# Vision transformer forward pass with recurrent-style attention and routed expert layers

A Trainium2 kernel in raw Bass, and a series of changes to it. Each change is traced through the code, then its result is given.

The kernel is written as one program per engine: sync issues the loads, the tensor engine does the matmuls and transposes into the eight banks of `ps`, and the scalar, vector and GPSIMD engines evacuate, normalise and mask. Every cross-engine order is a named semaphore, and `PER` with `wait_tile` turns a per-tile count into a running total. The attention part walks `NT` = 9 tiles, forming Gram matrices in `GRAM_BANK` that the scalar engine copies into `grams` for the GPSIMD masks and the vector engine scales into `nt`. The last expert part walks `E1 + NOV` windows in `up`, `silu`, the gating product, `down` and `result`, with the last `NOV` = 8 windows taking their weights from the two slots of `ov1`.

## The inputs

The reference program's inputs, by name, type and shape:

~~~text
x: float32 [32, 3, 96, 96]
L0_tok_W_main: float32 [64, 768]
L0_tok_b_main: float32 [64]
L0_tok_W_sx: float32 [16, 768]
L0_tok_b_sx: float32 [16]
L0_tok_W_sy: float32 [16, 768]
L0_tok_b_sy: float32 [16]
L0_tok_ln_g: float32 [128]
L0_tok_ln_b: float32 [128]
L0_attn_ke_w1: float32 [128, 128]
L0_attn_ke_b1: float32 [128]
L0_attn_ke_w2: float32 [128, 64]
L0_attn_ke_b2: float32 [64]
L0_attn_qe_w1: float32 [128, 128]
L0_attn_qe_b1: float32 [128]
L0_attn_qe_w2: float32 [128, 64]
L0_attn_qe_b2: float32 [64]
L0_attn_amp_w: float32 [128, 64]
L0_attn_amp_b: float32 [64]
L0_attn_v_w: float32 [128, 128]
L0_attn_v_b: float32 [128]
L0_attn_ln_g: float32 [128]
L0_attn_ln_b: float32 [128]
L0_attn_out_w: float32 [128, 128]
L0_attn_out_b: float32 [128]
L0_ffn_gamma: float32 [128]
L0_ffn_beta: float32 [128]
L0_ffn_Wd: float32 [64, 128, 128]
L0_ffn_spline_bases: float32 [64, 128, 16]
L0_ffn_spline_slopes: float32 [64, 128, 16]
L0_ffn_Wu: float32 [64, 128, 128]
L0_ffn_scale: float32 [64]
L1_attn_W_qkvb: float32 [1544, 128]
L1_attn_W_o: float32 [128, 512]
L1_attn_ln_g: float32 [128]
L1_attn_ln_b: float32 [128]
L1_ffn_gate_w: float32 [8, 128]
L1_ffn_w1: float32 [8, 512, 128]
L1_ffn_w2: float32 [8, 128, 512]
L1_ffn_w3: float32 [8, 512, 128]
L1_ffn_sw1: float32 [512, 128]
L1_ffn_sw2: float32 [128, 512]
~~~

## The kernel

This version passes the check below. Parts that the changes do not touch are left out, as marked.

~~~python
from contextlib import ExitStack
import concourse.bass as bass
from concourse import mybir
from concourse.alu_op_type import AluOpType as ALU
F32 = mybir.dt.float32
BF16 = mybir.dt.bfloat16
I32 = mybir.dt.int32
U8 = mybir.dt.uint8
ACT = mybir.ActivationFunctionType
X = mybir.AxisListType.X
D = 128
NIMG, NPATCH = 32, 36
TI = 11
PI = 3 * NPATCH
NI = TI * PI
NT = 9
N = NT * 128
IMG = 12 * 12
KF = 96
NBLK = (NIMG + 1) * IMG
CH = 396
EPS = 1e-5
# ... lines 23 to 25 left out
GRID = 16
NH, HD = 8, 64
INNER = 512
NOV = NT - 1
GRP = 4
TILES4 = [(0, 4), (4, 8), (8, 11)]
TILES9 = [(0, 4), (4, 8), (8, 9)]
CONST = [("ident", 128), ("maskimg", PI), ("maskN", 128), ("maskC", 128), ("maskS", 128), ("triS", 128), ("triI", 128),
         ("slot", N), ("tile_end", 8), ("expert1", E0), ("invnorm", 1), ("sin_scale", 1), ("sin_bias", 1), ("kcol", 1), ("k128", 1),
         ("slotcol", NT), ("keybias", E0), ("prefer", E1), ("one", 1)]
ROWS = ["tok_g", "tok_b", "v_b", "out_b", "l1_g", "l1_b"]
COLS = ["tok_bias", "ke_b1", "qe_b1", "ke_b2", "qe_b2", "amp_b", "ln_g", "ln_b", "gamma", "beta"]
def places():
    at, o = {}, 0
    for n, w in CONST:
# ... lines 41 to 43 left out
CAT, NCONST = places()
def vit_kernel(nc, A, out, stop=99, dbg=None):
    with ExitStack() as ctx:
        def sb(name, shape, dt=F32):
            return ctx.enter_context(nc.sbuf_tensor(name, shape, dt))
        cst = sb("cst", [128, NCONST])
        C = {n: cst[:, a:b] for n, (a, b) in CAT.items()}
        rows = sb("rows", [128, len(ROWS) * 128])
        R = {n: rows[:, i * 128:(i + 1) * 128] for i, n in enumerate(ROWS)}
# ... lines 53 to 70 left out
        B = [sb(f"B{i}", [128, NI if i < 4 else N + 128]) for i in range(6)]
        HA = sb("HA", [128, TI, 128])
        HB = sb("HB", [128, TI, 128])
# ... lines 74 to 100 left out
        def heads(t):
            return t[:, 0:NH * 128].rearrange("p (h f) -> p h f", h=NH)
# ... lines 103 to 123 left out
        gg = regA[:, 5632:6656].rearrange("p (u i) -> p u i", u=2)
        ov1 = regW[:, 13312:16384].rearrange("p (u w i) -> p u w i", u=2, w=3)
        ps = ctx.enter_context(nc.psum_tensor("ps", [128, 4096], F32))
        def bank(b, n=512, p=128):
            return ps[0:p, b * 512:b * 512 + n]
        S = {}
        def sems(*names):
            for n in names:
                S[n] = ctx.enter_context(nc.semaphore(n))
        sems("in_const", "in_tok", "in_blocks0", "in_blocks1", "in_blocks2", "in_wd", "in_wu", "in_att", "in_tab", "in_qkv", "in_ffn", "in_ffn2", "stored")
        sems("dve_step", "act_step", "pool_step", "consts_made", "pads_zero", "var_ready", "rstd_ready")
        sems("tok_ps", "tok_own", "tok_used", "h0_ready", "job_ps", "job_used", "z0_ready", "phase_held", "kq_ready", "score_ready",
             "retr_ready", "h1_ready", "h1b_ready", "z1_ready", "dve_h1b", "tab_rest", "y_final", "sgT_ready", "sig_ready", "key_ps", "key_used")
        sems("oh_ready", "rank_ps", "cnt_ready", "start_ps", "route_cols", "rows_ps", "pair_cols", "pairs_ps", "pairs_ready",
             "perm_made", "perm_used", "sorted_ps", "sorted_ready", "win_ps", "win_copied", "ov0_ready", "yT_ps",
             "accs_copied", "hn_ready", "posrow_ready")
        sems("tab_split", "tab_ps", "tab_used", "mask_ready", "mask_used", "hs_ready", "h2_ready", "h2T_ready", "rows_used")
        sems("qk_ps", "v_ps", "relu_done", "vb_done", "prod_done", "ft_ps", "ft_done", "gram_ps", "nt_done", "gram_used", "beta_ps", "beta_done", "xT_ps", "xT_done",
             "n_ps", "n_done", "w_done", "n2_ps", "n2_done", "a_ps", "a_done", "n4_done", "x_ps", "x8_done", "e_ps", "m_ps", "m_done", "masks_done", "grams_copied", "e_done",
             "d_done", "t_ps", "o_ps", "o_done", "ot_ps", "ot_done", "y_ps", "y_done", "l1_step", "rv_done", "scales_done")
        sems("h3_ready", "h3T_ready", "gate_ps", "s1_ps", "s1_used", "sh_ps", "up_ps", "silu_done", "up_used", "g_done",
             "y1_ps", "y1_copied", "ov1_ready", "ffn_wd_used", "h3T_ps", "top_ready", "wtop_exp", "es_copied")
        block = ctx.enter_context(nc.Block())
        count = {}
        WG = (E0 + NOV) // GRP
        def window_starts(eng, a, n):
            return nc.values_load_multi_w_load_instructions(
                offs[0:1, a:a + n], engines=[eng.engine], min_val=0, max_val=N,
                skip_runtime_bounds_check_because="slots, from counts of the N tokens, or N for the padding")[1]
        def late_weights(eng, a, n, top):
            return nc.values_load_multi_w_load_instructions(
                ovx[0:1, a:a + n], engines=[eng.engine], min_val=0, max_val=top,
                skip_runtime_bounds_check_because="an expert's number times its width, zero for unused windows")[1]
        def post(ins, name):
            ins.then_inc(S[name], 1)
            count[name] = count.get(name, 0) + 1
        def done(eng, ins, name):
            post(ins, name)
            eng.wait_ge(S[name], count[name])
        J = {}
# ... lines 164 to 167 left out
        def job_bank(n):
            return ((n + 6) % 8) * 512
        PER = dict(qk_ps=1, v_ps=1, relu_done=1, vb_done=1, prod_done=1, ft_ps=8, ft_done=8, gram_ps=4,
                   nt_done=4, grams_copied=4, masks_done=4, n_ps=2, n_done=2, w_done=2, n2_ps=2, n2_done=2, a_ps=2, a_done=2,
                   n4_done=2, x_ps=2, x8_done=2, m_ps=2, m_done=2, e_ps=2, e_done=2, t_ps=6, d_done=6, o_ps=2, o_done=2, ot_ps=1,
                   ot_done=1, y_ps=1, y_done=1, rv_done=1, scales_done=1)
        QK_BANK, V_BANK = 5, 7
        FT_BANK = [5, 6, 7, 6, 7, 6, 7, 6]
        GRAM_BANK = [5, 5, 5, 7]
        N_BANK, N2_BANK, A_BANK, X_BANK = [1, 3], [(2, 4), (0, 1)], [(3, 2), (4, 0)], [1, 3]
        M_BANK, E_BANK, T_BANK, O_BANK, OT_BANK, Y_BANK = [2, 4], [0, 1], [3, 2, 4, 0, 1, 3], [2, 4], 1, 0
        def wait_tile(eng, j):
            return lambda name, c: eng.wait_ge(S[name], j * PER[name] + c)
        @block.sync
        def _(sp):
            def load(dst, src, name):
                sp.dma_start(dst, src).then_inc(S[name], 16)
            load(tokw[:], A["tokw"], "in_tok")
            for c in range(3):
                a, b = 11 * IMG * c, 11 * IMG * (c + 1)
                load(blocks[:, :, a:b], A["blocks"][:, :, a:b], f"in_blocks{c}")
            load(rows[:], A["rows"].partition_broadcast(128), "in_const")
            load(cst[:], A["consts"], "in_const")
            load(cols[:], A["cols"], "in_const")
            load(scale_row[:], A["scale"].partition_broadcast(128), "in_const")
            load(attw[:], A["attw"], "in_att")
            load(wd, A["wd"], "in_wd")
            load(wu, A["wu"], "in_wu")
            load(qkvw[:], A["qkvw"], "in_qkv")
            load(wo[:], A["wo"], "in_qkv")
            load(gate[:], A["gate"], "in_qkv")
            sp.wait_ge(S["tok_ps"], 3)
            load(tab[0:E0, :], A["tab"], "in_tab")
            load(tab[E0:128, :], A["tab"], "in_tab")
            if stop > 3:
                sp.wait_ge(S["win_ps"], 2 * WG)
                for dst, n in ((w1, "w1"), (sw1, "sw1"), (sw2, "sw2")):
                    load(dst, A[n], "in_ffn")
                sp.wait_ge(S["y_done"], NT - 1)
                sp.wait_ge(S["v_ps"], NT)
                sp.wait_ge(S["masks_done"], 4 * NT)
                load(w3, A["w3"], "in_ffn2")
                load(w2, A["w2"], "in_ffn2")
            if stop < 5:
                for n, v in (("in_wd", 16), ("in_wu", 16), ("in_att", 16), ("in_tab", 32), ("in_qkv", 48)):
                    sp.wait_ge(S[n], v)
            if stop == 1:
                sp.wait_ge(S["h0_ready"], 1)
                sp.dma_start(dbg[0:PI, :], HA[0:PI, :, :].rearrange("p a b -> p (a b)")).then_inc(S["stored"], 16)
            elif stop == 2:
                sp.wait_ge(S["h1b_ready"], 3)
                sp.dma_start(dbg[:, 0:N], HB[:, 0:NT, :].rearrange("p a b -> p (a b)")).then_inc(S["stored"], 16)
            elif stop == 3:
                sp.wait_ge(S["h2_ready"], 1)
                sp.dma_start(dbg[:, 0:N], HA[:, 0:NT, :].rearrange("p a b -> p (a b)")).then_inc(S["stored"], 16)
            elif stop == 4:
                sp.wait_ge(S["h3_ready"], 1)
                sp.dma_start(dbg[:, 0:N], HB[:, 0:NT, :].rearrange("p a b -> p (a b)")).then_inc(S["stored"], 16)
            else:
                sp.wait_ge(S["y_final"], 1)
                sp.dma_start(out, HA[:, 0:NT, :]).then_inc(S["stored"], 16)
            sp.wait_ge(S["stored"], 16)
        @block.tensor
        def _(pe):
            I = C["ident"]
# ... lines 233 to 247 left out
            def job(n):
                if n >= 8:
                    pe.wait_ge(S["job_used"], n - 7)
                return job_bank(n)
            def tiles_T(what, src, p, groups, w):
                for g, (a, b) in enumerate(groups):
                    o = job(J[what] + g)
                    for t in range(a, b):
# ... lines 256 to 262 left out
            def att_w(i):
                return attw[:, i * 128:(i + 1) * 128]
            pe.wait_ge(S["in_const"], 64)
            pe.wait_ge(S["tok_used"], 3)
            for g, (a, b) in enumerate(TILES4):
                o = job(J["tokT"] + g)
                for t in range(a, b):
# ... lines 270 to 336 left out
            def route(E, r, dup):
                pe.wait_ge(S["oh_ready"], r + 1)
                for j in range(NT):
                    for i in range(j + 1):
                        nc.tensor.matmul(ps[:, j * E:(j + 1) * E], trib[:] if i == j else oneb[:], oh[:, i, 0, 0:E],
                                         start=(i == 0), stop=(i == j))
                M = dup * E
                for i in range(NT):
                    last = nc.tensor.matmul(ps[0:M, 1024:1025], oh[:, i, 0:dup, 0:E], oneb[:, 0:1],
                                            start=(i == 0), stop=(i == NT - 1))
                post(last, "rank_ps")
                pe.wait_ge(S["cnt_ready"], r + 1)
                cnt = small[0:E, 0:1]
                tri = C["triS"][0:E, 0:E]
                for d in range(dup):
                    nc.tensor.matmul(ps[d * E:d * E + E, 1536:1537], tri, cnt, start=True, stop=True)
                post(nc.tensor.matmul(ps[:, 2048:2048 + E], cnt.to_broadcast([E, 128]), tri, start=True, stop=True), "start_ps")
                pe.wait_ge(S["route_cols"], r + 1)
                o = 2560
                late, late128, last_slot = small[0:E, 3:4], small[0:E, 4:5], small[0:E, 5:6]
                nc.tensor.matmul(ps[0:NOV, o:o + E], late.to_broadcast([E, NOV]), C["triI"][0:E, 0:E], start=True, stop=True)
                nc.tensor.matmul(ps[0:NOV, o + 64:o + 64 + E], late.to_broadcast([E, NOV]), tri, start=True, stop=True)
                nc.tensor.matmul(ps[0:NOV, o + 128:o + 128 + E], last_slot.to_broadcast([E, NOV]), I[0:E, 0:E], start=True, stop=False)
                post(nc.tensor.matmul(ps[0:NOV, o + 128:o + 128 + E], late128.to_broadcast([E, NOV]), tri, start=False, stop=True), "rows_ps")
                pe.wait_ge(S["pair_cols"], r + 1)
                for c in range(2):
                    last = nc.tensor.matmul(ps[0:1, 3072 + c * 128:3072 + c * 128 + NOV], small[0:NOV, 9 + c:10 + c], I[0:NOV, 0:NOV],
                                            start=True, stop=True)
                post(last, "pairs_ps")
                pe.wait_ge(S["pairs_ready"], r + 1)
                for j in range(NT):
                    last = nc.tensor.matmul(ps[:, 1536 + j * 128:1536 + (j + 1) * 128], pos[:, j:j + 1].to_broadcast([128, 128]),
                                            I, start=True, stop=True)
                post(last, "rows_ps")
# ... lines 371 to 380 left out
            def zero_acc():
                for b, (s, e) in enumerate(TILES9):
                    nc.tensor.matmul(bank(5 + b, (e - s) * 128), zb[:, 0:128], zb[:, 0:(e - s) * 128], start=True, stop=False,
                                     skip_group_check=True)
# ... lines 385 to 394 left out
            def expert_windows(w, late, p):
                for g in range(WG):
                    at = window_starts(pe, g * GRP, GRP)
                    if g >= 4 or p > 0:
                        pe.wait_ge(S["win_copied"], (p * WG + g - 3) * GRP)
                    if g * GRP == E0:
                        pe.wait_ge(S["ov0_ready"], p + 1)
                    for i in range(GRP):
                        e = g * GRP + i
                        wt = w[:, e * 128:(e + 1) * 128] if e < E0 else late[:, (e - E0) * 128:(e - E0 + 1) * 128]
                        o = (g % 4) * 512 + i * 128
                        last = nc.tensor.matmul(ps[:, o:o + 128], wt, B[4][:, bass.ds(at[i], 128)], start=True, stop=True)
                    post(last, "win_ps")
            def columns_to_rows(r):
                for t in range(NT):
                    last = nc.tensor.transpose(ps[:, 1536 + t * 128:1536 + (t + 1) * 128], B[5][:, t * 128:(t + 1) * 128], I)
                post(last, "yT_ps")
# ... lines 412 to 438 left out
            pe.wait_ge(S["accs_copied"], 1)
            unsort(HA, 0)
            if stop == 3:
                return
            def mm(o, lhsT, rhs, n=128):
                return nc.tensor.matmul(ps[:, o:o + n], lhsT, rhs, start=True, stop=True)
            def per_half(h, head):
                for i in range(4):
                    last = head(4 * h + i, i)
                return last
            def gram_bank_free(j, q):
                wait_tile(pe, j)("nt_done", q + 1)
            def queries_keys(j):
                if j:
                    gram_bank_free(j - 1, 2)
                x = xT[:, j * 128:(j + 1) * 128]
                mm(QK_BANK * 512, x, qkvw[:, 0:512], 512)
                mm(QK_BANK * 512 + 512, x, qkvw[:, 512:1024], 512).then_inc(S["qk_ps"], 1)
            def values(j):
                if j:
                    gram_bank_free(j - 1, 3)
                mm(V_BANK * 512, xT[:, j * 128:(j + 1) * 128], qkvw[:, 1024:1536], 512).then_inc(S["v_ps"], 1)
            def features_T(j, h):
                w = wait_tile(pe, j)
                if h == 0:
# ... lines 464 to 468 left out
                for v in range(2):
                    for i, src in enumerate((8 + h, h)):
                        o = FT_BANK[h] * 512 + (v * 2 + i) * 128
                        last = nc.tensor.transpose(ps[:, o:o + 128], feat[:, v, src, :], I)
                last.then_inc(S["ft_ps"], 1)
            def gram(j, q):
                w = wait_tile(pe, j)
                w("ft_done", 2 * q + 2)
                if q in (1, 2):
                    gram_bank_free(j, q - 1)
                for i in range(2):
                    o = GRAM_BANK[q] * 512 + i * 256
                    for v in range(2):
                        last = nc.tensor.matmul(ps[:, o:o + 256], featT[:, 2 * q + i, v, 0:128], featT[:, 2 * q + i, v, :],
                                                start=(v == 0), stop=(v == 1))
                last.then_inc(S["gram_ps"], 1)
            def turn_n(j, h):
                wait_tile(pe, j)("nt_done", 2 * h + 2)
# ... lines 487 to 508 left out
            def below(j, h):
                w = wait_tile(pe, j)
                w("x8_done", h + 1)
                w("masks_done", 2 * h + 2)
                per_half(h, lambda hd, i: mm(M_BANK[h] * 512 + i * 128, ct[j % 2][:, hd, :], nn[:, hd, :])).then_inc(S["m_ps"], 1)
            def solve_first(j, h):
# ... lines 515 to 544 left out
            def both(piece, *args):
                for h in range(2):
                    piece(args[0], h, *args[1:])
# ... lines 548 to 594 left out
            for t in range(NT):
                last = nc.tensor.transpose(ps[:, t * 128:t * 128 + 128], HB[:, t, :], I)
            post(last, "h3T_ps")
            pe.wait_ge(S["h3T_ready"], 1)
            for t in range(NT):
                last = nc.tensor.matmul(ps[:, 1536 + t * E1:1536 + (t + 1) * E1], B[0][:, t * 128:(t + 1) * 128], gate[:],
                                        start=True, stop=True)
            post(last, "gate_ps")
            pe.wait_ge(S["in_ffn"], 48)
            n = 0
            for c in range(4):
# ... lines 606 to 611 left out
                    n += 1
            pe.wait_ge(S["s1_used"], 12)
            route(E1, 1, 1)
            sort(HB, 1)
            pe.wait_ge(S["in_ffn2"], 32)
            pe.wait_ge(S["sorted_ready"], 2)
            def up(k):
                if k % 4 == 0:
                    starts[:] = window_starts(pe, k, 4)
                if k >= 2:
                    pe.wait_ge(S["g_done"], k - 1)
                if k >= E1:
                    pe.wait_ge(S["ov1_ready"], k - E1 + 1)
                for v, w in enumerate((w1, w3)):
                    for c in range(4):
                        o = (k % 2) * 1024 + v * 512 + c * 128
                        wt = w[:, k * INNER + c * 128:k * INNER + (c + 1) * 128] if k < E1 else ov1[:, k % 2, v, c * 128:(c + 1) * 128]
                        last = nc.tensor.matmul(ps[:, o:o + 128], wt, B[4][:, bass.ds(starts[k % 4], 128)], start=True, stop=True)
                post(last, "up_ps")
            def down(k):
                pe.wait_ge(S["g_done"], k + 1)
                if k >= 2:
                    pe.wait_ge(S["y1_copied"], k - 1)
                for c in range(4):
                    wt = w2[:, k * INNER + c * 128:k * INNER + (c + 1) * 128] if k < E1 else ov1[:, k % 2, 2, c * 128:(c + 1) * 128]
                    last = nc.tensor.matmul(ps[:, 2048 + (k % 2) * 512:2176 + (k % 2) * 512], wt, gg[:, k % 2, c * 128:(c + 1) * 128],
                                            start=(c == 0), stop=(c == 3))
                post(last, "y1_ps")
            starts = []
            up(0)
            for k in range(1, E1 + NOV):
                up(k)
                down(k - 1)
            down(E1 + NOV - 1)
            pe.wait_ge(S["y1_copied"], E1 + NOV)
            columns_to_rows(1)
            for t in range(NT):
# ... lines 649 to 655 left out
        def _(act):
# ... lines 657 to 661 left out
            def consume(n):
                act.wait_ge(S["job_ps"], n + 1)
                return job_bank(n)
            def columns(what, dst, func, **kw):
                for g in range(3):
                    o = consume(J[what] + g)
                    post(nc.scalar.activation(dst[:, g * CH:(g + 1) * CH], ps[:, o:o + CH], func, **kw), "job_used")
            for g, (a, b) in enumerate(TILES4):
                o = consume(J["tokT"] + g)
                v = ps[0:PI, o:o + (b - a) * 128].rearrange("p (t q r e) -> p r t q e", q=4, r=2, e=16)
                nc.scalar.activation(HA[0:PI, a:b, 0:64].rearrange("p t (q e) -> p t q e", e=16), v[:, 1], ACT.Copy)
                post(nc.scalar.activation(HA[0:PI, a:b, 64:128].rearrange("p t (q e) -> p t q e", e=16), v[:, 0], ACT.Copy), "job_used")
            if stop == 1:
                return
            for g, (a, b) in enumerate(TILES4):
                o = consume(J["h0T"] + g)
                post(nc.scalar.activation(B[0][:, a * PI:b * PI], ps[:, o:o + (b - a) * PI], ACT.Copy), "job_used")
            columns("w1k", B[1], ACT.Gelu, bias=Cc["ke_b1"])
            columns("w1q", B[2], ACT.Gelu, bias=Cc["qe_b1"])
            columns("amp", B[5], ACT.Identity, bias=Cc["amp_b"])
            columns("w2k", B[3], ACT.Tanh, bias=Cc["ke_b2"])
            columns("w2q", B[4], ACT.Tanh, bias=Cc["qe_b2"])
            for g, (a, b) in enumerate(TILES4):
                o = consume(J["v"] + g)
                post(nc.scalar.activation(HB[0:PI, a:b, :], ps[0:PI, o:o + (b - a) * 128].rearrange("p (t d) -> p t d", d=128),
                                          ACT.Copy), "job_used")
            act.wait_ge(S["job_used"], J["v"] + 3)
            for i in range(2):
# ... lines 690 to 695 left out
            assert count["act_step"] == 7
            for g, (a, b) in enumerate(TILES4):
                o = consume(J["rnT"] + g)
                if g == 0:
# ... lines 700 to 723 left out
            def posrow(r):
                act.wait_ge(S["rows_ps"], 2 * r + 2)
                post(nc.scalar.activation(B[3][:, 0:N], ps[:, 1536:1536 + N], ACT.Copy), "posrow_ready")
# ... lines 727 to 734 left out
            def rows_out(r):
                act.wait_ge(S["yT_ps"], r + 1)
                post(nc.scalar.activation(HA[:, 0:NT, :], ps[:, 1536:1536 + N].rearrange("p (t d) -> p t d", d=128), ACT.Copy),
                     "accs_copied")
            posrow(0)
            act.wait_ge(S["perm_used"], 9)
            act.wait_ge(S["pairs_ready"], 1)
            post(nc.scalar.activation(B[4][:, 0:N].rearrange("p (g n) -> p g n", g=3),
                                      ps[:, 1536:3072].rearrange("p (g n) -> p g n", g=3)[:, :, 0:384], ACT.Identity,
# ... lines 744 to 760 left out
            def values(j):
# ... lines 762 to 765 left out
                nc.scalar.activation(vals, ps[:, V_BANK * 512:(V_BANK + 1) * 512].rearrange("p (h e) -> p h e", h=NH),
                                     ACT.Copy).then_inc(S["vb_done"], 1)
            def features_T(j, h):
                wait_tile(act, j)("ft_ps", h + 1)
                o = FT_BANK[h] * 512
                nc.scalar.activation(featT[:, h, :, :], ps[:, o:o + 512].rearrange("p (v f) -> p v f", v=2), ACT.Copy).then_inc(S["ft_done"], 1)
            def evac(dst, bank_, h):
                return nc.scalar.activation(dst[:, 4 * h:4 * h + 4, :], bank(bank_).rearrange("p (h f) -> p h f", h=4), ACT.Copy)
            act.wait_ge(S["xT_ps"], 1)
            nc.scalar.activation(xT, ps[:, 0:N], ACT.Copy).then_inc(S["xT_done"], 1)
            act.wait_ge(S["beta_ps"], 1)
            nc.scalar.activation(beta[:], bank(3, NT * NH).rearrange("p (t h) -> p t h", h=NH), ACT.Sigmoid).then_inc(S["beta_done"], 1)
            def copy_grams(j, q):
                w = wait_tile(act, j)
                w("gram_ps", q + 1)
                if q >= 2:
                    w("masks_done", q - 1)
                elif j:
                    wait_tile(act, j - 1)("masks_done", q + 3)
                nc.scalar.activation(grams[:, q % 2], bank(GRAM_BANK[q]).rearrange("p (h f) -> p h f", h=2), ACT.Copy).then_inc(S["grams_copied"], 1)
            relu_parts(0)
            values(0)
# ... lines 788 to 793 left out
            for j in range(NT):
# ... lines 795 to 811 left out
                for h in range(2):
                    w("e_ps", h + 1)
                    nc.scalar.activation(first[:, 4 * h:4 * h + 4, :], bank(E_BANK[h], 256).rearrange("p (h e) -> p h e", h=4),
                                         ACT.Copy).then_inc(S["e_done"], 1)
                if f < NT:
                    features_T(f, 2)
# ... lines 818 to 826 left out
                w("ot_ps", 1)
                nc.scalar.activation(outT, bank(OT_BANK), ACT.Copy).then_inc(S["ot_done"], 1)
                if f + 1 < NT:
                    relu_parts(f + 1)
            if stop == 4:
                return
            act.wait_ge(S["h3T_ps"], 1)
            post(nc.scalar.activation(B[0][:, 0:N], ps[:, 0:N], ACT.Copy), "h3T_ready")
            n = 0
            for c in range(4):
                for g in range(3):
                    act.wait_ge(S["s1_ps"], n + 1)
                    o = (6 + n % 2) * 512
                    post(nc.scalar.activation(gs[:, c * N + g * 384:c * N + (g + 1) * 384], ps[:, o:o + 384], ACT.Gelu), "s1_used")
                    n += 1
            act.wait_ge(S["top_ready"], 1)
            post(nc.scalar.activation(wtop[:], wtop[:], ACT.Exp), "wtop_exp")
            posrow(1)
            act.wait_ge(S["perm_used"], 27)
            post(nc.scalar.activation(B[4][:, 0:N].rearrange("p (g n) -> p g n", g=3),
                                      ps[:, 1536:3072].rearrange("p (g n) -> p g n", g=3)[:, :, 0:384], ACT.Copy), "sorted_ready")
            starts = []
            def silu(k):
                act.wait_ge(S["up_ps"], k + 1)
                if k >= 2:
                    act.wait_ge(S["g_done"], k - 1)
                post(nc.scalar.activation(sg[:, k % 2, :], ps[:, (k % 2) * 1024:(k % 2) * 1024 + 512], ACT.Silu), "silu_done")
            def result(k):
                if k % 4 == 0:
                    starts[:] = window_starts(act, k, 4)
                act.wait_ge(S["y1_ps"], k + 1)
                if k:
                    act.wait_ge(S["y1_copied"], k)
                post(nc.scalar.activation(B[5][:, bass.ds(starts[k % 4], 128)], ps[:, 2048 + (k % 2) * 512:2176 + (k % 2) * 512],
                                          ACT.Copy), "y1_copied")
            silu(0)
            for k in range(1, E1 + NOV):
                silu(k)
                result(k - 1)
            result(E1 + NOV - 1)
            rows_out(1)
        @block.gpsimd
        def _(pool):
            done(pool, nc.gpsimd.memset(mhalf[:], -0.5), "pool_step")
            nc.gpsimd.memset(zb[:], 0.0).then_inc(S["consts_made"], 1)
            nc.gpsimd.memset(oneb[:], 1.0).then_inc(S["consts_made"], 1)
            def inv_sqrt(n, p, t):
                pool.wait_ge(S["var_ready"], n)
                post(nc.gpsimd.tensor_tensor(rstd[0:p, 0:t], rstd[0:p, 0:t], mhalf[0:p, 0:t], ALU.pow), "rstd_ready")
            nc.gpsimd.memset(B[4][:, NI:], 0.0).then_inc(S["pads_zero"], 1)
            inv_sqrt(1, PI, TI)
            if stop == 1:
                return
            pool.wait_ge(S["in_tab"], 32)
            done(pool, nc.gpsimd.tensor_copy(tab_hi, tab), "pool_step")
            done(pool, nc.gpsimd.tensor_tensor(tab, tab, tab_hi, ALU.subtract), "pool_step")
            nc.gpsimd.tensor_copy(tab_hi[E0:128, :], tab[E0:128, :])
            done(pool, nc.gpsimd.tensor_copy(tab_lo, tab[0:E0, :]), "pool_step")
            done(pool, nc.gpsimd.tensor_tensor(tab_lo, tab[0:E0, :], tab_lo, ALU.subtract), "tab_split")
            inv_sqrt(2, PI, TI)
            inv_sqrt(3, PI, TI)
            if stop == 2:
                return
            inv_sqrt(4, 128, NT)
            pool.wait_ge(S["in_wd"], 16)
            pool.wait_ge(S["in_wu"], 16)
            pool.wait_ge(S["pairs_ready"], 1)
            at = late_weights(pool, 0, NOV, (E0 - 1) * 128)
            for w, dst in ((wd, ov_wd), (wu, ov_wu)):
                for i in range(NOV):
                    last = nc.gpsimd.tensor_copy(dst[:, i * 128:(i + 1) * 128], w[:, bass.ds(at[i], 128)])
                post(last, "ov0_ready")
            inv_sqrt(5, 128, NT)
            if stop == 3:
                return
            def one_minus_n(j, h):
                wait_tile(pool, j)("nt_done", 2 * h + 2)
                nc.gpsimd.tensor_tensor(ww[j % 2][:, 4 * h:4 * h + 4, :], C["ident"].unsqueeze(1).to_broadcast([128, 4, 128]),
                                        nt[j % 2][:, 4 * h:4 * h + 4, :], ALU.subtract).then_inc(S["w_done"], 1)
            def gram_masks(j, q):
                wait_tile(pool, j)("grams_copied", q + 1)
                two = slice(2 * q, 2 * q + 2)
                nc.gpsimd.tensor_tensor(ct[j % 2][:, two, :], grams[:, q % 2, :, 0:128],
                                        C["maskC"].unsqueeze(1).to_broadcast([128, 2, 128]), ALU.mult)
                nc.gpsimd.tensor_tensor(smm[j % 2][:, two, :], grams[:, q % 2, :, 128:256],
                                        C["maskS"].unsqueeze(1).to_broadcast([128, 2, 128]), ALU.mult).then_inc(S["masks_done"], 1)
            for j in range(NT):
                if j >= 2:
                    wait_tile(pool, j - 2)("o_ps", 2)
                gram_masks(j, 0)
                gram_masks(j, 1)
                one_minus_n(j, 0)
                gram_masks(j, 2)
                one_minus_n(j, 1)
                gram_masks(j, 3)
            inv_sqrt(6, 128, NT)
            inv_sqrt(7, 128, NT)
            if stop > 4:
                pool.wait_ge(S["in_ffn"], 48)
                pool.wait_ge(S["in_ffn2"], 32)
                pool.wait_ge(S["pairs_ready"], 2)
                at = late_weights(pool, 0, NOV, (E1 - 1) * INNER)
                for k in range(NOV):
                    if k >= 2:
                        pool.wait_ge(S["y1_ps"], E1 + k - 1)
                    for v, w in enumerate((w1, w3, w2)):
                        last = nc.gpsimd.tensor_copy(ov1[:, k % 2, v, :], w[:, bass.ds(at[k], INNER)])
                    post(last, "ov1_ready")
                inv_sqrt(8, 128, NT)
        @block.vector
        def _(dve):
            def step(ins):
                done(dve, ins, "dve_step")
            def norm(src, dst, p, t, n, stats_done=False):
                if not stats_done:
                    for i in range(t):
                        last = nc.vector.bn_stats(stats[0:p, i, :], src[0:p, i, :])
                    step(last)
                for i in range(t):
                    last = nc.vector.bn_aggr(mv[0:p, i, :], stats[0:p, i, :])
# ... lines 947 to 953 left out
            def over_tiles(row, p, t):
                return row[0:p, :].unsqueeze(1).to_broadcast([p, t, 128])
            def affine(buf, p, t, g, b, name):
                step(nc.vector.tensor_tensor(buf[0:p, 0:t, :], buf[0:p, 0:t, :], over_tiles(g, p, t), ALU.mult))
                done(dve, nc.vector.tensor_tensor(buf[0:p, 0:t, :], buf[0:p, 0:t, :], over_tiles(b, p, t), ALU.add), name)
# ... lines 959 to 993 left out
            done(dve, nc.vector.tensor_tensor(HB[0:PI, :, :], HB[0:PI, :, :], over_tiles(R["v_b"], PI, TI), ALU.add), "z0_ready")
            for g, (a, b) in enumerate(TILES4):
                n = J["score"] + g
                dve.wait_ge(S["job_ps"], n + 1)
# ... lines 998 to 1047 left out
            def route(E, r, dup, weight):
                M = dup * E
                dve.wait_ge(S["rank_ps"], r + 1)
                done(dve, nc.vector.tensor_copy(small[0:M, 0:1], ps[0:M, 1024:1025]), "cnt_ready")
                dve.wait_ge(S["start_ps"], r + 1)
                step(nc.vector.tensor_copy(small[0:M, 1:2], ps[0:M, 1536:1537]))
                step(nc.vector.tensor_tensor(small[0:M, 2:3], small[0:M, 1:2], small[0:M, 0:1], ALU.add))
                step(nc.vector.tensor_copy(srow[:, 0:E], ps[:, 2048:2048 + E]))
                step(nc.vector.tensor_tensor(rk[:, :, 0:E], ps[:, 0:NT * E].rearrange("p (t e) -> p t e", e=E),
                                             srow[:, 0:E].unsqueeze(1).to_broadcast([128, NT, E]), ALU.add))
                step(nc.vector.tensor_tensor(rk[:, :, 0:E], rk[:, :, 0:E], oh[:, :, 0, 0:E], ALU.mult))
                step(nc.vector.tensor_reduce(pos[:], rk[:, :, 0:E], X, ALU.add))
                step(nc.vector.tensor_scalar(k64[0:E, 0, 0:8], C["tile_end"][0:E, :], small[0:E, 0:1], None, ALU.is_lt, ALU.add,
                                             accum_out=small[0:E, 3:4]))
                step(nc.vector.tensor_scalar(small[0:E, 4:5], small[0:E, 3:4], 128.0, None, ALU.mult))
                step(nc.vector.tensor_scalar(small[0:E, 5:6], small[0:E, 2:3], -128.0, None, ALU.add))
                step(nc.vector.tensor_scalar(ohs[0:M, :], C["slot"][0:M, :], small[0:M, 1:2], None, ALU.is_ge))
                done(dve, nc.vector.scalar_tensor_tensor(ohs[0:M, :], C["slot"][0:M, :], small[0:M, 2:3], ohs[0:M, :],
                                                         ALU.is_lt, ALU.mult), "route_cols")
                dve.wait_ge(S["rows_ps"], 2 * r + 1)
                kc = C["kcol"][0:NOV, :]
                o = 2560
                in_k = k64[0:NOV, 0, 0:E]
                step(nc.vector.tensor_scalar(in_k, ps[0:NOV, o:o + E], kc, None, ALU.is_le))
                step(nc.vector.scalar_tensor_tensor(in_k, ps[0:NOV, o + 64:o + 64 + E], kc, in_k, ALU.is_le, ALU.subtract))
                step(nc.vector.scalar_tensor_tensor(k64[0:NOV, 1, 0:E], ps[0:NOV, o + 128:o + 128 + E], C["k128"][0:NOV, :], in_k,
                                                    ALU.subtract, ALU.mult, accum_out=small[0:NOV, 11:12]))
                step(nc.vector.scalar_tensor_tensor(k64[0:NOV, 2, 0:E], C["expert1"][0:NOV, 0:E], 1.0, in_k, ALU.mult, ALU.mult,
                                                    accum_out=small[0:NOV, 12:13]))
                step(nc.vector.tensor_scalar(small[0:NOV, 8:9], small[0:NOV, 12:13], 0.0, float(N), ALU.is_equal, ALU.mult))
                step(nc.vector.tensor_tensor(small[0:NOV, 10:11], small[0:NOV, 11:12], small[0:NOV, 8:9], ALU.add))
                step(nc.vector.tensor_scalar(small[0:NOV, 8:9], small[0:NOV, 12:13], 1.0, 0.0, ALU.subtract, ALU.max))
                done(dve, nc.vector.tensor_scalar(small[0:NOV, 9:10], small[0:NOV, 8:9], float(weight), None, ALU.mult), "pair_cols")
                dve.wait_ge(S["pairs_ps"], r + 1)
                nc.vector.tensor_copy(offs[0:1, 0:E], srow[0:1, 0:E])
                nc.vector.tensor_copy(offs[0:1, E:E + NOV], ps[0:1, 3200:3200 + NOV])
                done(dve, nc.vector.tensor_copy(ovx[0:1, :], ps[0:1, 3072:3072 + NOV]), "pairs_ready")
            def perm_to(r):
                for j in range(NT):
                    n = r * 18 + j
                    if n >= 2:
                        dve.wait_ge(S["perm_used"], n - 1)
                    post(nc.vector.tensor_scalar(B[1 + j % 2][:, 0:N], C["slot"], pos[:, j:j + 1], None, ALU.is_equal), "perm_made")
# ... lines 1091 to 1139 left out
            def per_head(v, h, n):
                return v[:, 4 * h:4 * h + 4].unsqueeze(2).to_broadcast([128, 4, n])
# ... lines 1142 to 1151 left out
                return nc.vector.tensor_reduce(sums[:] if v == 0 else srow[:, 0:16], feat[:, v], X, ALU.add, apply_absolute_value=True)
            def head_scales(j):
                hsc = hscs[:, j % 2]
                own(nc.vector.tensor_tensor(sums[:], sums[:], srow[:, 0:16], ALU.add))
                sq, sk = sums[:, 0:8], sums[:, 8:16]
                own(nc.vector.reciprocal(hsc[:, 1, :], sk))
                own(nc.vector.tensor_tensor(hsc[:, 2, :], hsc[:, 1, :], hsc[:, 1, :], ALU.mult))
                nc.vector.tensor_scalar(hsc[:, 3, :], sq, 8.0 * EPS, None, ALU.mult)
                own(nc.vector.tensor_tensor(hsc[:, 2, :], hsc[:, 2, :], beta[:, j, :], ALU.mult))
                wait_tile(dve, j)("vb_done", 1)
                nc.vector.tensor_tensor(rhs_v[j % 2], vals, sk.unsqueeze(2).to_broadcast([128, NH, 64]), ALU.mult).then_inc(S["rv_done"], 1)
            def gram(j, q):
                wait_tile(dve, j)("grams_copied", q + 1)
                g = bank(GRAM_BANK[q]).rearrange("p (h f) -> p h f", h=2)
                for i in range(2):
                    hd = 2 * q + i
                    last = nc.vector.scalar_tensor_tensor(nt[j % 2][:, hd, :], g[:, i, 0:128], hscs[:, j % 2, 2, hd:hd + 1],
                                                          C["maskN"], ALU.mult, ALU.mult)
                last.then_inc(S["nt_done"], 1)
            def plus_w(j, dst, bank_, h):
                return nc.vector.tensor_tensor(dst[:, 4 * h:4 * h + 4, :], bank(bank_).rearrange("p (h f) -> p h f", h=4),
                                               ww[j % 2][:, 4 * h:4 * h + 4, :], ALU.add)
            products(0)
            feature_sums(0, 0)
            own(feature_sums(0, 1))
# ... lines 1177 to 1235 left out
            dve.wait_ge(S["gate_ps"], 1)
            lg = key[:, :, 0:E1]
            step(nc.vector.tensor_copy(lg, ps[:, 1536:1536 + NT * E1].rearrange("p (t e) -> p t e", e=E1)))
            step(nc.vector.tensor_reduce(kmax[:], lg, X, ALU.max))
            done(dve, nc.vector.tensor_tensor(wtop[:], kmax[:], kmax[:], ALU.subtract), "top_ready")
            step(nc.vector.tensor_tensor(lg, lg, kmax[:].unsqueeze(2).to_broadcast([128, NT, E1]), ALU.is_equal))
            step(nc.vector.tensor_tensor(lg, lg, C["prefer"].unsqueeze(1).to_broadcast([128, NT, E1]), ALU.mult))
            step(nc.vector.tensor_reduce(kmax[:], lg, X, ALU.max))
            done(dve, nc.vector.tensor_tensor(oh[:, :, 0, 0:E1], lg, kmax[:].unsqueeze(2).to_broadcast([128, NT, E1]), ALU.is_equal), "oh_ready")
            dve.wait_ge(S["wtop_exp"], 1)
            step(nc.vector.reciprocal(scl[:], wtop[:]))
            step(nc.vector.tensor_tensor(scl[:], scl[:], wtop[:], ALU.mult))
            route(E1, 1, 1, INNER)
            perm_to(1)
            for k in range(E1 + NOV):
                dve.wait_ge(S["silu_done"], k + 1)
                if k >= 2:
                    dve.wait_ge(S["y1_ps"], k - 1)
                post(nc.vector.tensor_tensor(gg[:, k % 2, :], ps[:, (k % 2) * 1024 + 512:(k % 2) * 1024 + 1024], sg[:, k % 2, :],
                                             ALU.mult), "g_done")
            perm_from(1)
            dve.wait_ge(S["perm_used"], 36)
            for t in range(NT):
                last = nc.vector.tensor_scalar(HA[:, t, :], ps[:, 2560 + t * 128:2560 + (t + 1) * 128], scl[:, t:t + 1], None, ALU.mult)
            step(last)
            dve.wait_ge(S["sh_ps"], 1)
            step(nc.vector.tensor_tensor(HA[:, 0:NT, :], ps[:, 0:N].rearrange("p (t d) -> p t d", d=128), HA[:, 0:NT, :], ALU.add))
            step(nc.vector.tensor_tensor(HA[:, 0:NT, :], HA[:, 0:NT, :], HB[:, 0:NT, :], ALU.add))
            done(dve, norm(HA, HA, 128, NT, 8), "y_final")
def pack(a):
# ... lines 1266 to 1272 left out
    def part(w, hy, hx, k):
        w = w.reshape(-1, 3, 2, 8, 2, 2, 4)
        return w[:, :, hy, :, hx, k, :].transpose(1, 2, 3, 0).reshape(KF, -1)
# ... lines 1276 to 1310 left out
    o["gate"] = a["L1_ffn_gate_w"].T
    o["w1"] = a["L1_ffn_w1"].transpose(2, 0, 1).reshape(128, -1)
    o["w3"] = a["L1_ffn_w3"].transpose(2, 0, 1).reshape(128, -1)
    o["w2"] = a["L1_ffn_w2"].reshape(E1, 128, 4, 128).transpose(3, 0, 2, 1).reshape(128, -1)
    o["sw1"] = a["L1_ffn_sw1"].T
    o["sw2"] = a["L1_ffn_sw2"].reshape(128, 4, 128).transpose(2, 1, 0).reshape(128, -1)
# ... lines 1317 to 1340 left out
def kernel(**inputs):
# ... lines 1342 to 1346 left out
    A = {k: nc.dram_tensor(f"in_{k}", v.shape, F32, kind="ExternalInput").ap() for k, v in packed.items()}
    out = nc.dram_tensor("out", (128, NT, 128), F32, kind="ExternalOutput").ap()
# ... lines 1349 to 1352 left out
~~~

## The check

Each version is built for the chip and then run in the instruction-level simulator with its race detector on. The run must end, and the outputs must be finite and agree with the reference within bounds. A version can fail by a data race (a PSUM bank conflict among them), a semaphore race, a deadlock, NaN or inf, wrong values, a read of memory that it has not written, or a refusal by the build. The simulator fills memory that was never written with NaN and refuses most reads of bytes that still belong to an earlier tile.

## Change 1, to the kernel above

~~~diff
--- before.py
+++ after.py
@@ -142,7 +142,7 @@
              "n_ps", "n_done", "w_done", "n2_ps", "n2_done", "a_ps", "a_done", "n4_done", "x_ps", "x8_done", "e_ps", "m_ps", "m_done", "masks_done", "grams_copied", "e_done",
              "d_done", "t_ps", "o_ps", "o_done", "ot_ps", "ot_done", "y_ps", "y_done", "l1_step", "rv_done", "scales_done")
         sems("h3_ready", "h3T_ready", "gate_ps", "s1_ps", "s1_used", "sh_ps", "up_ps", "silu_done", "up_used", "g_done",
-             "y1_ps", "y1_copied", "ov1_ready", "ffn_wd_used", "h3T_ps", "top_ready", "wtop_exp", "es_copied")
+             "y1_ps", "y1_copied", "ov_up_ready", "ov_down_ready", "ffn_wd_used", "h3T_ps", "top_ready", "wtop_exp", "es_copied")
         block = ctx.enter_context(nc.Block())
         count = {}
         WG = (E0 + NOV) // GRP
@@ -621,7 +621,7 @@
                 if k >= 2:
                     pe.wait_ge(S["g_done"], k - 1)
                 if k >= E1:
-                    pe.wait_ge(S["ov1_ready"], k - E1 + 1)
+                    pe.wait_ge(S["ov_up_ready"], k - E1 + 1)
                 for v, w in enumerate((w1, w3)):
                     for c in range(4):
                         o = (k % 2) * 1024 + v * 512 + c * 128
@@ -845,7 +845,7 @@
             act.wait_ge(S["perm_used"], 27)
             post(nc.scalar.activation(B[4][:, 0:N].rearrange("p (g n) -> p g n", g=3),
                                       ps[:, 1536:3072].rearrange("p (g n) -> p g n", g=3)[:, :, 0:384], ACT.Copy), "sorted_ready")
-            starts = []
+            starts, places = [], []
             def silu(k):
                 act.wait_ge(S["up_ps"], k + 1)
                 if k >= 2:
@@ -859,10 +859,16 @@
                     act.wait_ge(S["y1_copied"], k)
                 post(nc.scalar.activation(B[5][:, bass.ds(starts[k % 4], 128)], ps[:, 2048 + (k % 2) * 512:2176 + (k % 2) * 512],
                                           ACT.Copy), "y1_copied")
+            def late_down(k):
+                if k == E1:
+                    places[:] = late_weights(act, 0, NOV, (E1 - 1) * INNER)
+                post(nc.scalar.activation(ov1[:, k % 2, 2, :], w2[:, bass.ds(places[k - E1], INNER)], ACT.Copy), "ov_down_ready")
             silu(0)
             for k in range(1, E1 + NOV):
                 silu(k)
                 result(k - 1)
+                if E1 <= k + 1 < E1 + NOV:
+                    late_down(k + 1)
             result(E1 + NOV - 1)
             rows_out(1)
         @block.gpsimd
@@ -922,16 +928,6 @@
             inv_sqrt(6, 128, NT)
             inv_sqrt(7, 128, NT)
             if stop > 4:
-                pool.wait_ge(S["in_ffn"], 48)
-                pool.wait_ge(S["in_ffn2"], 32)
-                pool.wait_ge(S["pairs_ready"], 2)
-                at = late_weights(pool, 0, NOV, (E1 - 1) * INNER)
-                for k in range(NOV):
-                    if k >= 2:
-                        pool.wait_ge(S["y1_ps"], E1 + k - 1)
-                    for v, w in enumerate((w1, w3, w2)):
-                        last = nc.gpsimd.tensor_copy(ov1[:, k % 2, v, :], w[:, bass.ds(at[k], INNER)])
-                    post(last, "ov1_ready")
                 inv_sqrt(8, 128, NT)
         @block.vector
         def _(dve):
@@ -1247,7 +1243,15 @@
             step(nc.vector.tensor_tensor(scl[:], scl[:], wtop[:], ALU.mult))
             route(E1, 1, 1, INNER)
             perm_to(1)
+            dve.wait_ge(S["in_ffn"], 48)
+            dve.wait_ge(S["in_ffn2"], 32)
+            places = late_weights(dve, 0, NOV, (E1 - 1) * INNER)
             for k in range(E1 + NOV):
+                if E1 <= k + 1 < E1 + NOV:
+                    dve.wait_ge(S["up_ps"], k)
+                    for v, w in enumerate((w1, w3)):
+                        last = nc.vector.tensor_copy(ov1[:, (k + 1) % 2, v, :], w[:, bass.ds(places[k + 1 - E1], INNER)])
+                    post(last, "ov_up_ready")
                 dve.wait_ge(S["silu_done"], k + 1)
                 if k >= 2:
                     dve.wait_ge(S["y1_ps"], k - 1)
~~~

The change moves the late expert copies into `ov1` from GPSIMD to the vector engine (`w1`, `w3`, posting `ov_up_ready`) and the scalar engine (`w2`, in `late_down`, posting `ov_down_ready`). Two things are to be checked: whether `late_down(k)` has finished writing `ov1[:, k % 2, 2, :]` before `down(k)` reads it, and whether each `ov1` slot is rewritten only after its previous `up` or `down` has read it.

Scalar trip `k - 1` runs `silu(k - 1)`, `result(k - 2)`, `late_down(k)`; `silu(k)` opens trip `k`. `down(k)` waits for `S["g_done"], k + 1`, which the vector engine posts only after `silu_done` reaches `k + 1`. The Trainium skill's PSUM page states that ScalarE's queue is strict FIFO and that attached increments fire on completion, so this `silu_done` stands behind the `w2` copy, although `down` does not name `ov_down_ready`. The source has landed too: `silu(E1 - 1)` needs `up_ps`, and `up` runs behind `pe.wait_ge(S["in_ffn2"], 32)`.

The `w2` slot `k % 2` was last read, if at all, by `down(k - 2)`, which posts `y1_ps` number `k - 1`; `result(k - 2)` waits for that count just before `late_down(k)`. For `w1` and `w3`, vector trip `k` writes slot `(k + 1) % 2`, last read, if at all, by `up(k - 1)`, behind `dve.wait_ge(S["up_ps"], k)`, the count `up(k - 1)` posts. `up(k + 1)` then waits for `ov_up_ready` at `k - E1 + 2`, which this trip posts. Both rewrites follow their readers.

Verdict: it passes the check.

Result: the version passed the check.

## Change 2, to the kernel above

~~~diff
--- before.py
+++ after.py
@@ -448,6 +448,7 @@
                 return last
             def gram_bank_free(j, q):
                 wait_tile(pe, j)("nt_done", q + 1)
+                wait_tile(pe, j)("grams_copied", q + 1)
             def queries_keys(j):
                 if j:
                     gram_bank_free(j - 1, 2)
~~~

The change makes `gram_bank_free` on the tensor engine wait for `grams_copied` as well as `nt_done`, at the same tile and the same count `q + 1`. Two things are to be checked: whether `copy_grams` can post that `grams_copied` count without needing tensor work that stands behind the wait, and whether the count names the copy of the very bank that the caller is about to overwrite.

On the vector engine `gram(j, q)` begins with `wait_tile(dve, j)("grams_copied", q + 1)`, a total of `4j + q + 1`, and its last instruction raises `nt_done` to the same total, `PER` giving both semaphores 4 per tile. The tensor engine's existing wait on `nt_done` at `4j + q + 1` therefore passes only after `grams_copied` has reached `4j + q + 1`. When the new wait is met its condition is already true, so it asks for no tensor work that the older wait did not already need, and it closes no circle.

`GRAM_BANK` is `[5, 5, 5, 7]`. `queries_keys(j)` passes index 2 of tile `j - 1`, the third and last Gram matrix in bank 5, and then writes from `QK_BANK` = 5. `values(j)` passes index 3, bank 7, and writes `V_BANK` = 7. `gram(j, q)` for `q` 1 or 2 passes `q - 1`, bank 5, and writes bank 5. In each case count `q + 1` is the copy of the bank about to be overwritten, so both its readers are finished.

Verdict: it passes the check.

Result: the version passed the check.

## Change 3, on top of change 1

~~~diff
--- before.py
+++ after.py
@@ -632,6 +632,8 @@
                 pe.wait_ge(S["g_done"], k + 1)
                 if k >= 2:
                     pe.wait_ge(S["y1_copied"], k - 1)
+                if k >= E1:
+                    pe.wait_ge(S["ov_down_ready"], k - E1 + 1)
                 for c in range(4):
                     wt = w2[:, k * INNER + c * 128:k * INNER + (c + 1) * 128] if k < E1 else ov1[:, k % 2, 2, c * 128:(c + 1) * 128]
                     last = nc.tensor.matmul(ps[:, 2048 + (k % 2) * 512:2176 + (k % 2) * 512], wt, gg[:, k % 2, c * 128:(c + 1) * 128],
~~~

The change makes `down(k)` on the tensor engine wait, for `k >= E1`, until `ov_down_ready` reaches `k - E1 + 1` before its matmuls. Two things are to be checked: whether the scalar engine can reach and post `late_down(k)` without needing the result of that same `down(k)`, and whether `late_down(k + 2)` rewrites `ov1[:, k % 2, 2, :]` only after `down(k)` has read it.

In the version it starts from, scalar trip `k - 1` runs `silu(k - 1)`, `result(k - 2)` and then `late_down(k)`. The first two wait for `up_ps` at `k`, `g_done` at `k - 2`, `y1_ps` at `k - 1` and `y1_copied` at `k - 2`. On the tensor engine these rest on `up(k - 1)` and `down(k - 2)`, both issued earlier than `up(k)`, `down(k - 1)`, `up(k + 1)`, `down(k)`. `up(k + 1)` itself needs `ov_up_ready` at `k - E1 + 2`, which vector trip `k` posts once `up_ps` is at `k`. The calls cover `E1` to `E1 + NOV - 1`, eight posts, and `late_down(k)` posts number `k - E1 + 1`, exactly the count awaited. Nothing on that path needs `down(k)`.

`late_down(k + 2)` follows `result(k)` in scalar trip `k + 1`. `result(k)` waits for `y1_ps` at `k + 1`, posted by the fourth matmul of `down(k)`. The Trainium skill's TensorE page has matmuls complete in program order, so all four reads of `ov1[:, k % 2, 2, :]` precede the rewrite.

Verdict: it passes the check.

Result: the version passed the check.
